# A change to a kernel

A Trainium2 kernel in raw Bass. Each change is traced through the code before it is run; then its result is given, and at the end why.

## The inputs

The reference program's inputs, by name, type and shape:

~~~text
L0_attn_x: float32 [1, 2048, 128]
L0_attn_ln_gamma: float32 [128]
L0_attn_ln_beta: float32 [128]
L0_attn_w_qkv: float32 [128, 384]
L0_attn_b_qkv: float32 [384]
L0_attn_w_out: float32 [128, 128]
L0_attn_b_out: float32 [128]
L0_ffn_ln1_g: float32 [128]
L0_ffn_ln1_b: float32 [128]
L0_ffn_ln2_g: float32 [128]
L0_ffn_ln2_b: float32 [128]
L0_ffn_Wq: float32 [128, 128]
L0_ffn_bq: float32 [128]
L0_ffn_Wk: float32 [128, 128]
L0_ffn_bk: float32 [128]
L0_ffn_Wv: float32 [128, 128]
L0_ffn_bv: float32 [128]
L0_ffn_Wo: float32 [128, 128]
L0_ffn_bo: float32 [128]
L0_ffn_Wr: float32 [128, 8]
L0_ffn_br: float32 [8]
L0_ffn_e_w1: float32 [8, 128, 512]
L0_ffn_e_b1: float32 [8, 512]
L0_ffn_e_w2: float32 [8, 512, 128]
L0_ffn_e_b2: float32 [8, 128]
L1_attn_W_in: float32 [128, 256]
L1_attn_conv_w: float32 [256, 1, 4]
L1_attn_conv_b: float32 [256]
L1_attn_W_x: float32 [256, 40]
L1_attn_W_dt: float32 [8, 256]
L1_attn_b_dt: float32 [256]
L1_attn_A_log: float32 [256, 16]
L1_attn_D: float32 [256]
L1_attn_W_out: float32 [256, 128]
L1_ffn_weight: float32 [128, 128]
L1_ffn_alpha: float32 [1]
L1_ffn_bias: float32 [128]
L2_attn_Wq: float32 [128, 128]
L2_attn_bq: float32 [128]
L2_attn_Wk: float32 [128, 128]
L2_attn_bk: float32 [128]
L2_attn_Wv: float32 [128, 128]
L2_attn_bv: float32 [128]
L2_attn_Wo: float32 [128, 128]
L2_attn_bo: float32 [128]
L2_attn_orf: float32 [32, 8]
L2_ffn_rW1: float32 [64, 128]
L2_ffn_rb1: float32 [64]
L2_ffn_ln_g: float32 [64]
L2_ffn_ln_b: float32 [64]
L2_ffn_rW2: float32 [8, 64]
L2_ffn_rb2: float32 [8]
L2_ffn_qW: float32 [8, 128, 128]
L2_ffn_qb: float32 [8, 128]
L2_ffn_kW: float32 [8, 128, 128]
L2_ffn_kb: float32 [8, 128]
L2_ffn_vW: float32 [8, 128, 128]
L2_ffn_vb: float32 [8, 128]
L2_ffn_oW: float32 [8, 128, 128]
L2_ffn_ob: float32 [8, 128]
L3_attn_conv_w: float32 [4, 1, 128]
L3_attn_conv_b: float32 [128]
L3_attn_Wp: float32 [128, 128]
L3_attn_bp: float32 [128]
L3_attn_Ws: float32 [128, 64]
L3_attn_bs: float32 [64]
L3_attn_A_log: float32 [64]
L3_attn_dt_log: float32 [64]
L3_attn_Wo: float32 [64, 128]
L3_attn_bo: float32 [128]
L3_ffn_W_router: float32 [128, 4]
L3_ffn_W1: float32 [4, 128, 512]
L3_ffn_b1: float32 [4, 512]
L3_ffn_Wo: float32 [512, 128]
L3_ffn_bo: float32 [128]
L3_ffn_ln_gamma: float32 [128]
L3_ffn_ln_beta: float32 [128]
~~~

## The kernel

This version passes the check below. Parts that the changes do not touch are left out, as marked.

~~~python
import concourse.bass as bass
from concourse import mybir
from contextlib import ExitStack
import numpy as np
F32 = mybir.dt.float32
BF16 = mybir.dt.bfloat16
ALU = mybir.AluOpType
ACT = mybir.ActivationFunctionType
X = mybir.AxisListType.X
P = 128
T = 2048
NT = T // P
# ... lines 13 to 15 left out
NPAIR = H // 2
# ... lines 17 to 22 left out
MASKED = -1e30
class Chain:
    def __init__(self, eng, sem):
        self.eng, self.sem, self.n = eng, sem, 0
# ... lines 27 to 33 left out
        sb = self.sb
# ... lines 35 to 45 left out
        self.identb = sb(ctx, "identity_bf16", [P, P], BF16)
        self.ps = ctx.enter_context(nc.psum_tensor("psum", [P, 8, 512], F32))
    def sb(self, ctx, name, shape, dtype):
        return ctx.enter_context(self.nc.sbuf_tensor(f"{self.layer}{name}", shape, dtype))
    def sem(self, name):
        s = self.nc.alloc_semaphore(name=f"{self.layer}{name}")
        self.sems.append(s)
        return s
# ... lines 54 to 74 left out
        last = v.bn_stats(c.moments[:, t, :], src[:, t, :])
    link(last)
    for t in range(NT):
        last = v.bn_aggr(c.mean_var[:, t, :], c.moments[:, t, :])
# ... lines 79 to 83 left out
        last = v.tensor_scalar(dst[:, t, :], src[:, t, :], c.mean_var[:, t, 0:1], c.rstd[:, t:t + 1], ALU.subtract, ALU.mult)
# ... lines 85 to 93 left out
        ins = c.nc.tensor.transpose(c.ps[:, bank0 + t // 4, (t % 4) * P:(t % 4 + 1) * P], src[:, t, :], c.ident[:, :])
# ... lines 95 to 101 left out
        ins = c.nc.tensor.matmul(c.ps[:, bank0 + t // 4, (t % 4) * P:(t % 4 + 1) * P],
                                 srcT[:, t * P:(t + 1) * P], w, start=True, stop=True)
# ... lines 104 to 129 left out
        sb, nc = c.sb, c.nc
# ... lines 131 to 133 left out
        self.kx = sb(ctx, "k_parts", [P, 2, NPAIR, T], BF16)
        self.v = sb(ctx, "v_and_ones", [P, 2, NT, H, HD + 1], F32)
        self.q = sb(ctx, "q_parts", [P, 3, NPAIR, P], BF16)
        self.prob = c.qk[:, :, :].rearrange("p a (b j k q) -> p (a b) j k q", b=2, j=2, k=2)
        self.mx = sb(ctx, "chunk_max", [P, H, NC], F32)
        self.negm = sb(ctx, "minus_max", [P, H], F32)
        self.rest = sb(ctx, "minus_max_rest", [P, 4, 4], F32)
# ... lines 141 to 147 left out
        self.ones = sb(ctx, "ones_rows", [3, T], BF16)
        self.wp = sb(ctx, "w_head_order", [P, 2, P], F32)
        self.q_dram = nc.dram_tensor(f"{c.layer}q_rows_dram", [2, NPAIR, HD, NR, T], BF16, kind="Internal").ap()
        self.k_rows_dram = nc.dram_tensor(f"{c.layer}k_rows_dram", [2, NPAIR, HD, NR, T], BF16, kind="Internal").ap()
        self.k_dram = nc.dram_tensor(f"{c.layer}k_parts_dram", [8, 2, NPAIR, HD, NR, T], BF16, kind="Internal").ap()
# ... lines 153 to 155 left out
        self.c, self.at, self.buffers = c, at, buffers
        self.filled, self.ones_set = c.sem("attn_filled"), c.sem("attn_ones_set")
    def gpsimd(self):
        g, at = self.c.nc.gpsimd, self.at
# ... lines 160 to 162 left out
    def wait(self, eng):
        eng.wait_ge(self.filled, self.FILLS)
# ... lines 165 to 168 left out
    def place(self, sp, k):
        ones = self.at.ones[:, :].unsqueeze(1).to_broadcast([3, NPAIR, T])
        for j in range(2):
            sp.dma_start(self.at.kx[64 * j + ROWS:64 * j + ROWS + 3, k, :, :], ones).then_inc(self.ones_set, 16)
# ... lines 173 to 192 left out
    def steps(self, tile):
        return tile // 2 + 1 if self.causal else NT // 2
# ... lines 195 to 202 left out
class Ring:
    BANK0, BANKS = 4, 3
    def __init__(self, span, lead, tiles, routed):
        self.span, self.lead, self.late = span, lead, 2 if span.causal else 1
        self.tiles, self.routed = tiles, routed
        self.orders = [self.fills(i) for i in range(tiles + 1)]
        self.size = len(self.orders[1])
        self.base = [self.size - len(self.orders[0]) if routed else 0]
# ... lines 211 to 216 left out
    def due(self, i, s):
        steps = self.span.steps(i)
# ... lines 219 to 226 left out
        if self.routed and s in (14, 17):
# ... lines 228 to 231 left out
    def fills(self, i):
        if i == self.tiles:
            return [(0, 0), (0, 1), "out", "turn", "proj"] if self.routed else ["out"]
        steps = 4 * self.span.steps(i)
# ... lines 236 to 241 left out
    def place(self, i, name):
        return self.orders[i].index(name)
    def number(self, i, n):
        return self.base[i] + n if isinstance(i, int) else i * self.size + n
    def bank(self, i, n):
        return self.BANK0 + (self.base[i] + n if isinstance(i, int) else n) % self.BANKS
    def free_when(self, i, n):
        return self.number(i, n + 1)
    def read_when(self, i, n):
        return self.number(i, n + 1 + self.BANKS)
def share(n, u, steps):
    return range(u * n // steps, (u + 1) * n // steps)
def attention_loop(c, at, lead, tri=None, routed=None, keys_placed=None):
    nc = c.nc
    G = 4
    tiles = routed.tiles if routed else NT
    span = Span(tri is not None)
    ring = Ring(span, lead, tiles, routed is not None)
    SLOTS = 3
# ... lines 261 to 279 left out
    def kx(tile):
# ... lines 281 to 286 left out
    s2_ready, s2_read, pv_done = c.sem("attn_s2_ready"), c.sem("attn_s2_read"), c.sem("attn_pv_done")
# ... lines 288 to 291 left out
    if routed:
        k_loaded = [[c.sem(f"attn_k_loaded{k}{g}") for g in range(G)] for k in range(2)]
# ... lines 294 to 299 left out
    QL = 16 * (2 * NR if routed else 2)
# ... lines 301 to 306 stand in the diff
            def load_q(tile):
                slot, loaded = tile % SLOTS, q_loaded[tile % 2]
# ... lines 309 to 409 left out
        def _(pool):
            g_ = nc.gpsimd
# ... lines 412 to 418 left out
            def same(dst, src):
                ones = at.one[:, :] if len(src.shape) == 2 else at.one[:, :].unsqueeze(2)
                return g_.tensor_tensor(dst, src, ones.to_broadcast(list(src.shape)), ALU.mult)
            def split(src, parts, rest, link, ready):
# ... lines 423 to 425 left out
                g_.tensor_tensor(parts[2], rest, parts[1], ALU.subtract).then_inc(ready, 1)
            link = Link()
            def split_max(g, tile):
                pool.wait_ge(negm_ready, tile * G + (g + 1))
# ... lines 430 to 433 left out
            if routed:
                for k in range(2):
                    if k:
                        pool.wait_ge(q_loaded[0], QL)
                    pool.wait_ge(first_q_copied, k + 1)
# ... lines 439 to 459 stand in the diff
                        split_q()
# ... lines 461 to 468 left out
            if routed:
                for k in range(2):
                    pool.wait_ge(routed.gathered[k], (done + (1 if k else 3)) * 8)
        @block.tensor
        def _(pe):
            def first_pass(g, unit, tile, halves=(0, 1)):
                chunks = span.chunks(tile)
                pp, chunk = unit // chunks, unit % chunks
# ... lines 477 to 486 left out
                diagonal = tri is not None and chunk == chunks - 1
                if 1 in halves:
                    pe.wait_ge(s1_read, span.max_base(tile) + (n + 1))
# ... lines 490 to 498 left out
            def second_pass(s, halves, i):
                steps = span.steps(i)
                g, u = s // steps, s % steps
# ... lines 502 to 531 stand in the diff
                            m = 2 * pp + j
                            last = nc.tensor.matmul(oT[32 * m:32 * m + HD + 1, g * P:(g + 1) * P], vx(i)[:, kt, 4 * g + m, :],
                                                    at.prob[:, s % 4, j, kk, pp * P:(pp + 1) * P], start=kt == 0, stop=u == steps - 1 and kt == kts[-1])
# ... lines 535 to 538 left out
            def turn_out(i, n):
                pe.wait_ge(s2_read, ring.free_when(i, n))
# ... lines 541 to 579 left out
            def causal_tile(i):
                steps = span.steps(i)
                last_step = G * steps - 1
                for s in range(G * steps):
# ... lines 584 to 594 left out
                    if s == 0 and i > 0:
                        before = G * span.steps(i - 1) - 1
# ... lines 597 to 796 left out
        attention_loop(c, at, 3, keys_placed=keys_placed)
        attention_out(c, w_out, b_out, c.n, then_into_x=True)
def attention_layer(c, at, loads, norms, wq, wk, wv, bq, bk, bv, fixed):
# ... lines 800 to 803 left out
    q_psum, k_psum, v_psum = c.sem("q_psum"), c.sem("k_psum"), c.sem("v_psum")
    v_ready = c.sem("v_ready")
    hi_ready, rest_ready, mid_ready, lo_ready = ([c.sem(f"{n}_ready{m}") for m in "kq"] for n in ("hi", "rest", "mid", "lo"))
    k_stored, q_stored, keys_placed = c.sem("k_stored"), c.sem("q_stored"), [c.sem(f"keys_placed{g}") for g in range(NPAIR // 2)]
    ps = c.ps
    def free(v):
        return v.rearrange("p t d -> p (t d)").bitcast(BF16)
    parts = ((at.hi[:, :], at.mid[:, :], at.lo[:, :]),
             (free(c.a[:, 0:NT // 2, :]), free(c.a[:, NT // 2:, :]), at.q[:, 0:2, :, :].rearrange("p k a q -> p (k a q)")))
    rest = (c.kT, c.qT)
# ... lines 814 to 909 left out
        link(c.nc.vector.tensor_tensor(into[:, sl, :], into[:, sl, :], c.ps[:, bank0 + b, :].rearrange("p (t d) -> p t d", t=4), ALU.add))
# ... lines 911 to 930 stand in the diff
    E = 8
# ... lines 932 to 963 left out
def l0_router(c, ctx, ins, E, mix, bias):
    nc = c.nc
    ps = c.ps
    with ExitStack() as rctx:
# ... lines 968 to 975 left out
        h_ready, hT_psum, hT_ready, drawn = c.sem("r_h_ready"), c.sem("r_hT_psum"), c.sem("r_hT_ready"), c.sem("r_order_drawn")
        b1_psum, b1_ready, lg_psum, shifted, exp_ready = (c.sem("r_" + n) for n in ("b1_psum", "b1_ready", "lg_psum", "shifted", "exp_ready"))
        mix_ready, mixT_psum, mixT_ready, b2_psum = (c.sem("r_" + n) for n in ("mix_ready", "mixT_psum", "mixT_ready", "b2_psum"))
# ... lines 979 to 1050 left out
    ps = c.ps
    F = 4
    K = 2 * NC
# ... lines 1054 to 1140 left out
    def vector(self, dve, link, eps=1e-5):
# ... lines 1142 to 1150 left out
    link(c.nc.scalar.activation(magnitude, x, ACT.Abs, bias=bias))
    link(c.nc.scalar.activation(magnitude, magnitude, ACT.Exp, scale=-1.0))
# ... lines 1153 to 1157 left out
    ps = c.ps
# ... lines 1159 to 1296 left out
        for row, dst in zip((n, n + self.n_states), self.buffers[k]):
            eng.dma_start(dst, self.dram[row:row + 1, half * self.HALF:(half + 1) * self.HALF].to_broadcast([P, self.HALF])).then_inc(self.loaded[k], 16)
    def wait(self, eng, m):
        k = m % len(self.buffers)
        eng.wait_ge(self.loaded[k], (m // len(self.buffers) + 1) * 32)
        return self.buffers[k]
def mamba_scan(c, ctx, rows, DS, a, dvec, delta, dx, xv):
    nc = c.nc
    ps = c.ps
    TH, S, AHEAD = rows.HALF, 2 * DS, len(rows.buffers)
# ... lines 1307 to 1384 left out
    ps = c.ps
# ... lines 1386 to 1389 left out
        ones, thr = c.sb(ctx, "ones", [P, P], F32), c.sb(ctx, "threshold", [P, 3], F32)
        norm = NormBlock(c)
        w_loaded, chain, sums_ready, total_psum, w_ready, wT_psum, wT_ready, y_psum = (c.sem(n) for n in (
            "w_loaded", "chain", "sums_ready", "total_psum", "w_ready", "wT_psum", "wT_ready", "y_psum"))
# ... lines 1394 to 1430 left out
def l2_performer(c, ins):
    nc = c.nc
    c.layer = "l2a_"
    M, G, EPS = 32, 4, 1e-6
    W = 4 * (HD + 1)
    ps = c.ps
# ... lines 1437 to 1621 left out
class Routed:
    def __init__(self, c, ctx, E, K):
        nc, sb = c.nc, c.sb
        self.E = E
        self.tiles = K * T // P - 1 + E
        self.listed = self.tiles + 2
        self.least = K * T // P + 1
# ... lines 1629 to 1635 stand in the diff
        self.turned = sb(ctx, "turned_heads_and_tokens", [P, 2, P], F32)
# ... lines 1637 to 1667 stand in the diff
    QUARTERS = 4
    with ExitStack() as ctx:
# ... lines 1670 to 1673 left out
        probs, masked, sel, mix, tmp = (c.sb(ctx, n, [P, NT, E], F32) for n in ("probs", "masked", "selected", "mix", "tmp"))
        choice = c.sb(ctx, "choice", [P, K, NT, E], F32)
        best = c.sb(ctx, "best", [P, K, NT], F32)
# ... lines 1677 to 1692 stand in the diff
        hT, mixT = c.qk[0:W, 1, :], c.qk[0:E, 0, :]
        rest = c.b[:, :, :].rearrange("p t d -> p (t d)")
        scratch = at.kx[:, 1].rearrange("p a t -> p (a t)").bitcast(F32)
# ... lines 1696 to 1712 stand in the diff
                        (b2[:, :], row_view(ins["L2_ffn_rb2"], E)), (ob[:, :], ins["L2_ffn_ob"])]
        ROUTER_LOADS = 16 * len(router_loads)
        DRAWN = E + NT + 3
        def per_token(s, width):
            return s.unsqueeze(2).to_broadcast([P, NT, width])
        def per_column(s, width):
            return s.unsqueeze(1).to_broadcast([P, NT, width])
        with nc.Block() as block:
            @block.sync
            def _(sp):
                def store_part(e, which):
                    n = len(range(NR)[ROWS_OF_K[which]])
                    for j in range(2):
                        sp.dma_start(at.k_dram[e, j, :, :, ROWS_OF_K[which], :].rearrange("p d n t -> (p d) n t"),
                                     parts[e % 2][which][64 * j:64 * j + 64, :].unsqueeze(1).to_broadcast([64, n, T])).then_inc(parts_stored[e % 2], 16)
                def store_expert(e):
                    sp.wait_ge(hi_ready, 4 * e + 4)
                    store_part(e, 0)
# ... lines 1731 to 1741 stand in the diff
                    sp.dma_start(w[:, 0, n, :], ins[f"L2_ffn_{m}W"][0]).then_inc(w_loaded, 16)
                sp.dma_start(b_rows[:, 0, :], ins["L2_ffn_kb"]).then_inc(b_loaded, 16)
                sp.dma_start(b_rows[:, 1, :], ins["L2_ffn_qb"]).then_inc(b_loaded, 16)
# ... lines 1745 to 1759 stand in the diff
                    sp.wait_ge(parts_stored[k], 96 * (E // 2))
            @block.gpsimd
            def _(pool):
                fixed.gpsimd()
                draw_order(c, pool, order, E, drawn)
                for t in range(NT):
# ... lines 1766 to 1799 stand in the diff
                def turn_weights(e):
# ... lines 1801 to 1804 left out
                    if e > 2:
                        pe.wait_ge(wT_ready, 3 * e)
# ... lines 1807 to 1809 left out
                def project_keys(e):
                    pe.wait_ge(wT_ready, 3 * e + 3)
                    pe.wait_ge(rest_ready, 4 * e)
                    project_channels(c, wT[:, e, 0, :], c.nT, 0, k_psum)
                def project_values(e, quarters):
                    for q in quarters:
# ... lines 1816 to 1821 stand in the diff
                                                    start=True, stop=True)
                        last.then_inc(v_psum, 1)
# ... lines 1824 to 1840 left out
                def add_out_bias(k):
# ... lines 1842 to 1846 left out
                    last.then_inc(ob_psum, 1)
# ... lines 1848 to 1857 left out
                pe.wait_ge(norm.nT_ready, NC)
# ... lines 1859 to 1867 stand in the diff
                for k in range(NC):
# ... lines 1869 to 1879 left out
                pe.wait_ge(drawn, DRAWN)
                pe.wait_ge(sel_ready, 1)
# ... lines 1882 to 1888 stand in the diff
                pe.wait_ge(of_tile_ready, 1)
                nc.tensor.transpose(ps[0:1, 7, 0:P], of_tile[:, :], c.ident[:, :]).then_inc(of_tile_psum, 1)
# ... lines 1891 to 1893 left out
                pe.wait_ge(of_tile_read, 1)
                for k in range(NC):
                    turn_mix(k)
                project_values(5, range(QUARTERS))
# ... lines 1898 to 1908 stand in the diff
                    bank = min(4 + e, 6)
                    act.wait_ge(wT_psum, e + 1)
                    nc.scalar.activation(split_pairs(wT[:, e, 0, :]), pair_order(ps[:, bank, P:2 * P]), ACT.Copy).then_inc(wT_ready, 1)
                    nc.scalar.activation(wT[:, e, 1:3, :].rearrange("p n d -> p (n d)"), ps[:, bank, 2 * P:4 * P], ACT.Copy).then_inc(wT_ready, 1)
                    nc.scalar.activation(split_heads(w_q[:, e, 0:P]), head_order(ps[:, bank, 0:P]), ACT.Copy).then_inc(wT_ready, 1)
                def keys_hi(e):
                    if e >= 2:
                        act.wait_ge(parts_stored[e % 2], 96 * (e // 2))
                    for n in range(NC):
                        act.wait_ge(k_psum, 4 * e + n + 1)
                        nc.scalar.activation(parts[e % 2][0][:, n * 512:(n + 1) * 512], ps[:, n, :], ACT.Identity, bias=bk[:, e:e + 1]).then_inc(hi_ready, 1)
# ... lines 1920 to 1970 left out
            def _(dve):
                v = nc.vector
                link = Chain(dve, chain)
                def keys_rest(e):
                    dve.wait_ge(mid_ready, e)
                    dve.wait_ge(lo_ready, e)
                    for b in range(NC):
                        dve.wait_ge(hi_ready, 4 * e + b + 1)
# ... lines 1979 to 1987 stand in the diff
                    for q in quarters:
                        n = QUARTERS * e + q
                        dve.wait_ge(v_psum, n + 1)
                        v.tensor_tensor(at.v[:, e % 2, 4 * q:4 * q + 4, :, 0:HD], ps[:, 4 + n % 2, :].rearrange("p (t h d) -> p t h d", t=4, h=H),
                                        bv[:, e, :].rearrange("p (h d) -> p h d", h=H).unsqueeze(1).to_broadcast([P, 4, H, HD]), ALU.add).then_inc(v_ready, 1)
                norm.vector(dve, link)
# ... lines 1994 to 2013 stand in the diff
                keys_rest(1)
                values(1, range(QUARTERS))
                dve.wait_ge(lg_psum, 1)
                link(v.tensor_tensor(masked[:, :, :], ps[:, 7, 0:NT * E].rearrange("p (t e) -> p t e", e=E), per_column(b2[:, :], E), ALU.add))
# ... lines 2018 to 2030 stand in the diff
                keys_rest(3)
                link(v.tensor_tensor(total[:, :], best[:, 0, :], best[:, 1, :], ALU.add))
                link(v.reciprocal(tie[:, :], total[:, :]))
                for k in range(K):
                    link(v.tensor_tensor(gate[:, k, :], best[:, k, :], tie[:, :], ALU.mult))
                link(v.tensor_tensor(mix[:, :, :], choice[:, 0], per_token(gate[:, 0, :], E), ALU.mult))
# ... lines 2037 to 2047 stand in the diff
                link(v.tensor_tensor(end[:, :], offset[:, NT - 1, :], counts[:, NT - 1, :], ALU.add))
                link(v.tensor_tensor(more[:, :, :], end[:, :].unsqueeze(2).to_broadcast([P, E, NT]),
# ... lines 2050 to 2054 left out
                link(v.tensor_tensor(end[:, :], first[:, :], tiles_of[:, :], ALU.add))
                link(v.tensor_scalar(passed[:, :], end[:, :], index, None, ALU.is_le))
# ... lines 2057 to 2094 stand in the diff
    gathered, added = [c.sem(f"c_gathered{n}") for n in range(NT // B)], c.sem("c_added")
    y = (c.a, c.b)
    with nc.Block() as block:
        @block.gpsimd
        def _(pool):
            for t in range(NT):
                for k in range(2):
                    nc.gpsimd.indirect_dma_start(out=y[k][:, t, :], out_offset=None, in_=rt.y_dram.rearrange("i p d -> (i p) d"),
                                                 in_offset=bass.IndirectOffsetOnAxis(ap=y_row[:, k, t:t + 1], axis=0)).then_inc(gathered[t // B], 16)
# ... lines 2104 to 2115 left out
    ps = c.ps
# ... lines 2117 to 2196 left out
def l3_ffn(c, ins, out):
    nc = c.nc
    c.layer = "l3f_"
    E, F = 4, 4
    NPART, STEP = 3, 32
    K = NPART * STEP
    ps = c.ps
# ... lines 2204 to 2214 left out
        w_loaded, b1_loaded, experts_loaded, chain, drawn = (c.sem(n) for n in ("w_loaded", "b1_loaded", "experts_loaded", "chain", "drawn"))
# ... lines 2216 to 2417 left out
    arrays, ins = {}, {}
# ... lines 2419 to 2421 left out
        ins[name] = nc.dram_tensor(f"in_{name}_dram", a.shape, _mybir.dt.from_np(a.dtype), kind="ExternalInput").ap()
# ... lines 2423 to 2429 left out
~~~

## The check

Each version is built for the chip and then run in the instruction-level simulator with its race detector on. The run must end, and the outputs must be finite and agree with the reference within bounds. A version can fail by a data race, a semaphore race, a deadlock, NaN or inf, wrong values, a read of memory that it has not written, or a refusal by the build. The simulator fills memory that was never written with NaN and refuses most reads of bytes that still belong to an earlier tile.

## Change 1, to the kernel above

~~~diff
--- before.py
+++ after.py
@@ -301,6 +301,8 @@
     KL = 16 * 2 * 2
     ML = 16 * 2
     VL = KL
+    if tri is not None:
+        masked = c.sem("attn_masked")
     with nc.Block() as block:
         @block.sync
         def _(sp):
@@ -439,21 +441,28 @@
                     split_q()
             for g in range(lead):
                 split_max(g, 0)
+            def mask_keys(i, g):
+                s = (g + 1) * span.steps(i) - 1
+                kk = i % 2
+                for j in range(2):
+                    pool.wait_ge(s2_read, ring.read_when(i, ring.place(i, (s, j))))
+                    block = at.prob[:, s % 4, j, kk, :].rearrange("p (a q) -> p a q", a=2)
+                    g_.affine_select(out=block, in_=block, compare_op=ALU.is_ge, fill=0.0, base=0, pattern=[[0, 2], [1, P]],
+                                     channel_multiplier=-1).then_inc(masked, 1)
             def divided(i):
                 pool.wait_ge(rden_ready, i)
                 dst = c.heads[:, 0:1, :] if routed else c.heads[:, i:i + 1, :]
                 g_.tensor_tensor(dst.rearrange("p a (h d) -> p (a h) d", d=HD), at.out[:, :, 0:HD],
                                  at.rden[:, :].unsqueeze(2).to_broadcast([P, H, HD]), ALU.mult).then_inc(heads_ready, 1)
             def whole_tile(i):
-                if routed:
-                    routed.load_index(pool, i + 2, i % 2)
                 for g in range(G):
                     group, tile = first_pass_of(i, g)
+                    if tri is not None:
+                        mask_keys(i, g)
                     if tri is None and g == 1 and i > 0:
                         divided(i)
                     if routed and g == 0:
-                        pool.wait_ge(routed.list_loaded, i * 16 + 48)
-                        routed.gather(pool, i % 2)
+                        routed.gather(pool, i + 2)
                     if routed and g == 2:
                         pool.wait_ge(q_loaded[(i + 1) % 2], ((i + 1) // 2 + 1) * QL)
                         pool.wait_ge(s2_read, ring.read_when(i, ring.place(i, "q")))
@@ -502,30 +511,26 @@
                 if u == 0 and 0 in halves:
                     pe.wait_ge(max_loaded[g], i * ML + ML)
                 kts = span.key_tiles(i, u)
-                diagonal = tri is not None and i in kts
                 place = [ring.place(i, (s, j)) for j in range(2)]
                 for j in halves:
                     pe.wait_ge(s2_read, ring.free_when(i, place[j]))
                 for kk, kt in enumerate(kts):
                     for pp in range(2):
                         pair = 2 * g + pp
-                        opening, closing = kk == 0 and pp == 0, kt == kts[-1] and pp == 1
+                        closing = kt == kts[-1] and pp == 1
                         for j in halves:
                             last = nc.tensor.matmul(c.ps[:, ring.bank(i, place[j]), (2 * kk + pp) * P:(2 * kk + pp + 1) * P],
                                                     kx(i)[64 * j:64 * j + ROWS + 3, pair, kt * P:(kt + 1) * P],
                                                     at.q[64 * j:64 * j + ROWS + 3, i % SLOTS, pair, :],
-                                                    start=opening or not diagonal, stop=not diagonal)
-                            if closing and not diagonal:
+                                                    start=True, stop=True)
+                            if closing:
                                 last.then_inc(s2_ready, 1)
-                if diagonal:
-                    kk = len(kts) - 1
-                    for j in halves:
-                        nc.tensor.matmul(c.ps[:, ring.bank(i, place[j]), 2 * kk * P:(2 * kk + 2) * P], c.identb[:, :],
-                                         tri.key[:, :].unsqueeze(1).to_broadcast([P, 2, P]), start=False, stop=True).then_inc(s2_ready, 1)
             def weighted_values(s, i):
                 steps = span.steps(i)
                 g, u = s // steps, s % steps
                 kts = span.key_tiles(i, u)
+                if tri is not None and i in kts:
+                    pe.wait_ge(masked, (i * G + g + 1) * 2)
                 for kk, kt in enumerate(kts):
                     for pp in range(2):
                         for j in range(2):
@@ -911,20 +916,16 @@
 class DiagonalMask:
     def __init__(self, c, ctx):
         self.query = c.sb(ctx, "mask_by_query", [P, P], BF16)
-        self.key = c.sb(ctx, "mask_by_key", [P, P], BF16)
         nc = c.nc
         drawn = c.sem("mask_drawn")
         with nc.Block() as block:
             @block.gpsimd
             def _(pool):
                 nc.gpsimd.memset(self.query[:, :], 0.0).then_inc(drawn, 1)
-                nc.gpsimd.memset(self.key[:, :], 0.0).then_inc(drawn, 1)
-                pool.wait_ge(drawn, 2)
+                pool.wait_ge(drawn, 1)
                 nc.gpsimd.affine_select(out=self.query[:, :], in_=self.query[:, :], compare_op=ALU.is_ge, fill=MASKED,
                                         base=0, pattern=[[-1, P]], channel_multiplier=1).then_inc(drawn, 1)
-                nc.gpsimd.affine_select(out=self.key[:, :], in_=self.key[:, :], compare_op=ALU.is_ge, fill=MASKED,
-                                        base=0, pattern=[[1, P]], channel_multiplier=-1).then_inc(drawn, 1)
-                pool.wait_ge(drawn, 4)
+                pool.wait_ge(drawn, 2)
 def l0_ffn(c, at, ins):
     nc = c.nc
     c.layer = "l0f_"
@@ -1629,7 +1630,7 @@
         self.rounds = sb(ctx, "rounds", [1, 1], mybir.dt.int32)
         self.expert_of = sb(ctx, "expert_of_tile", [1, self.listed], mybir.dt.int32)
         self.q = sb(ctx, "gathered_tokens", [P, 2, P], F32)
-        self.index = sb(ctx, "gathered_index", [P, 2], mybir.dt.uint32)
+        self.index = sb(ctx, "token_of_tile_row", [P, self.listed], mybir.dt.uint32)
         self.qparts = sb(ctx, "gathered_q_parts", [P, 3, P], BF16)
         self.qT = sb(ctx, "gathered_qT", [P, P], F32)
         self.qrest = sb(ctx, "gathered_q_rest", [P, P], F32)
@@ -1637,31 +1638,26 @@
         self.w_q_now = sb(ctx, "w_q_now", [P, 2, P + 1], F32)
         self.y = sb(ctx, "y", [P, P], F32)
         self.w_out_now = sb(ctx, "w_out_now", [P, P], F32)
-        self.list_loaded, self.gathered = c.sem("rt_list_loaded"), [c.sem(f"rt_gathered{k}") for k in range(2)]
-        self.list_dram = nc.dram_tensor("query_list_dram", [self.listed, P], mybir.dt.uint32, kind="Internal").ap()
+        self.gathered = [c.sem(f"rt_gathered{k}") for k in range(2)]
         self.n_dram = nc.dram_tensor("normalised_tokens_dram", [T, P], F32, kind="Internal").ap()
         self.w_q_dram = nc.dram_tensor("expert_w_q_dram", [E, P, P + 1], F32, kind="Internal").ap()
         self.v_dram = nc.dram_tensor("expert_v_dram", [E, P, NT, H, HD + 1], F32, kind="Internal").ap()
         self.w_out_dram = nc.dram_tensor("expert_w_out_dram", [E, P, P], F32, kind="Internal").ap()
         self.y_dram = nc.dram_tensor("expert_y_dram", [self.tiles + 1, P, P], F32, kind="Internal").ap()
-    def load_index(self, pool, tile, k):
-        pool.dma_start(self.index[:, k:k + 1], self.list_dram[bass.ds(tile, 1)].rearrange("a (p b) -> (a p) b", b=1)).then_inc(self.list_loaded, 16)
-    def gather(self, pool, k):
-        pool.indirect_dma_start(out=self.q[:, k, :], out_offset=None, in_=self.n_dram[:, :],
-                                in_offset=bass.IndirectOffsetOnAxis(ap=self.index[:, k:k + 1], axis=0)).then_inc(self.gathered[k], 16)
+    def gather(self, pool, tile):
+        pool.indirect_dma_start(out=self.q[:, tile % 2, :], out_offset=None, in_=self.n_dram[:, :],
+                                in_offset=bass.IndirectOffsetOnAxis(ap=self.index[:, tile:tile + 1], axis=0)).then_inc(self.gathered[tile % 2], 16)
 def l2_ffn(c, at, ins, fixed):
     c.layer = "l2f_"
     E, K = 8, 2
     with ExitStack() as ctx:
         rt = Routed(c, ctx, E, K)
         gate = c.sb(ctx, "gate", [P, K, NT], F32)
-        slot = c.sb(ctx, "slot", [P, K, NT], mybir.dt.uint32)
-        row = c.sb(ctx, "row", [P, NT], mybir.dt.uint32)
         y_row = c.sb(ctx, "y_row", [P, K, NT], mybir.dt.uint32)
-        l2_front(c, at, ins, rt, gate, slot, row, y_row, fixed)
+        l2_front(c, at, ins, rt, gate, y_row, fixed)
         attention_loop(c, at, 3, routed=rt)
         l2_collect(c, rt, gate, y_row)
-def l2_front(c, at, ins, rt, gate, slot, row, y_row, fixed):
+def l2_front(c, at, ins, rt, gate, y_row, fixed):
     nc, ps = c.nc, c.ps
     E, K = rt.E, 2
     W = P // 2
@@ -1677,16 +1673,17 @@
         tie, total = c.sb(ctx, "tie", [P, NT], F32), c.sb(ctx, "total", [P, NT], F32)
         order, edge = c.sb(ctx, "order", [P, E], F32), c.sb(ctx, "edge", [P, NT], F32)
         before, ones = c.sb(ctx, "before", [P, P], F32), c.sb(ctx, "ones", [P, P], F32)
-        ranks, offset = c.sb(ctx, "ranks", [P, 2 * P + 1], F32), c.sb(ctx, "tile_offset", [P, NT, E], F32)
+        ranks, offset = c.sb(ctx, "ranks", [P, 3 * P + 1], F32), c.sb(ctx, "tile_offset", [P, NT, E], F32)
         more, tiles_of = c.sb(ctx, "more", [P, E, NT], F32), c.sb(ctx, "tiles_of", [P, E], F32)
         first, end = c.sb(ctx, "first_tile", [P, E], F32), c.sb(ctx, "end_tile", [P, E], F32)
         many = c.sb(ctx, "many", [P, 2], F32)
         passed, of_tile = c.sb(ctx, "passed", [P, E], F32), c.sb(ctx, "of_tile", [P, 1], F32)
-        where = c.sb(ctx, "where", [P, NT], F32)
+        where, tile_of = c.sb(ctx, "where", [P, K, NT], F32), c.sb(ctx, "tile_of", [P, K, NT], F32)
+        edges, at_row = c.sb(ctx, "tile_edges", [P, rt.listed + 1], F32), c.sb(ctx, "row_less_128", [P, P], F32)
+        token = c.sb(ctx, "token", [P, NT], F32)
         b_rows, b_order = c.sb(ctx, "b_kq_rows", [E, 2, P], F32), c.sb(ctx, "b_kq_order", [E, 2, P], F32)
         bk, w_q = c.sb(ctx, "b_k", [P, E], F32), c.sb(ctx, "w_and_b_q", [P, E, P + 1], F32)
         blank_y = c.sb(ctx, "blank_y", [P, P], F32)
-        blank = c.sb(ctx, "blank_list", [rt.listed, P], mybir.dt.uint32)
         parts = ((at.hi, at.mid, at.lo), [c.sb(ctx, f"other_{n}", [P, T], BF16) for n in ("hi", "mid", "lo")])
         h = c.qk[:, 0, 0:T // 2].rearrange("p (t w) -> p t w", w=W)
         hh = c.qk[:, 0, T // 2:T].rearrange("p (t w) -> p t w", w=W)
@@ -1696,17 +1693,24 @@
         w = scratch[:, 0:4 * E * P].rearrange("p (e n d) -> p e n d", e=E, n=4)
         wT = scratch[:, 4 * E * P:7 * E * P].rearrange("p (e n d) -> p e n d", e=E, n=3)
         bv = scratch[:, 7 * E * P:8 * E * P].rearrange("p (e d) -> p e d", e=E)
+        spare = at.kx[:, 0].rearrange("p a t -> p (a t)").bitcast(F32)
+        PASSED, CHOSEN = K * NT * P, K * NT * (P + rt.listed + 1)
+        in_row = spare[:, 0:PASSED].rearrange("p (k t q) -> p k t q", k=K, t=NT)
+        reached = spare[:, PASSED:CHOSEN].rearrange("p (k t n) -> p k t n", k=K, t=NT)
+        in_tile = spare[:, CHOSEN:CHOSEN + K * NT * rt.listed].rearrange("p (k t n) -> p k t n", k=K, t=NT)
         used = rt.least + 1
         norm = NormBlock(c)
         (w_loaded, all_w_loaded, rw_loaded, b_loaded, bv_loaded, drawn, chain, b_ordered, rw_psum, rw_ready, wT_psum, wT_ready,
          h_psum, h_added, hvar_ready, hstd_ready, h_ready, hT_psum, hT_ready, lg_psum, shifted, exp_ready, sel_ready, rank_psum,
-         mix_ready, mixT_psum, mixT_ready, slots_ready, of_tile_ready, of_tile_psum, of_tile_read, ob_psum, ob_added) = (c.sem("r_" + n) for n in (
+         mix_ready, mixT_psum, mixT_ready, of_tile_ready, of_tile_psum, of_tile_read,
+         in_tile_ready, in_row_ready, index_psum, index_ready, ob_psum, ob_added) = (c.sem("r_" + n) for n in (
              "w_loaded", "all_w_loaded", "rw_loaded", "b_loaded", "bv_loaded", "drawn", "chain", "b_ordered", "rw_psum", "rw_ready", "wT_psum", "wT_ready",
              "h_psum", "h_added", "hvar_ready", "hstd_ready", "h_ready", "hT_psum", "hT_ready", "lg_psum", "shifted", "exp_ready", "sel_ready", "rank_psum",
-             "mix_ready", "mixT_psum", "mixT_ready", "slots_ready", "of_tile_ready", "of_tile_psum", "of_tile_read", "ob_psum", "ob_added"))
-        (k_psum, hi_ready, rest_ready, mid_ready, lo_ready, v_psum, v_ready, o_stored, n_stored, blanked, y_blanked, scattered) = (
+             "mix_ready", "mixT_psum", "mixT_ready", "of_tile_ready", "of_tile_psum", "of_tile_read",
+             "in_tile_ready", "in_row_ready", "index_psum", "index_ready", "ob_psum", "ob_added"))
+        (k_psum, hi_ready, rest_ready, mid_ready, lo_ready, v_psum, v_ready, o_stored, n_stored, blanked, y_blanked) = (
             c.sem("p_" + n) for n in ("k_psum", "hi_ready", "rest_ready", "mid_ready", "lo_ready", "v_psum", "v_ready", "o_stored", "n_stored",
-                                      "blanked", "y_blanked", "scattered"))
+                                      "blanked", "y_blanked"))
         parts_stored, v_stored = ([c.sem(f"p_{n}_stored{k}") for k in range(2)] for n in ("parts", "v"))
         router_loads = [(w1[:, :], ins["L2_ffn_rW1"]), (w2[:, :], ins["L2_ffn_rW2"]), (b1[:, :], row_view(ins["L2_ffn_rb1"], W)),
                         (g1[:, :], column(ins["L2_ffn_ln_g"])), (g0[:, :], column(ins["L2_ffn_ln_b"])),
@@ -1731,11 +1735,14 @@
                     sp.wait_ge(wT_ready, 3 * e + 3)
                     sp.dma_start(rt.w_out_dram[e], wT[:, e, 2, :]).then_inc(o_stored, 16)
                     sp.dma_start(rt.w_q_dram[e], w_q[:, e, :]).then_inc(o_stored, 16)
+                    sp.wait_ge(mid_ready, e + 1)
+                    store_part(e, 1)
                     sp.wait_ge(v_ready, QUARTERS * (e + 1))
                     sp.dma_start(rt.v_dram[e].rearrange("p t h d -> p (t h d)"),
                                  at.v[:, e % 2].rearrange("p t h d -> p (t h d)")).then_inc(v_stored[e % 2], 16)
-                    sp.wait_ge(mid_ready, e + 1)
-                    store_part(e, 1)
+                    if e == E - 1:
+                        sp.wait_ge(o_stored, 32 * E)
+                        fixed.place(sp, 1)
                     sp.wait_ge(lo_ready, e + 1)
                     store_part(e, 2)
                 for n, m in enumerate("qkvo"):
@@ -1745,15 +1752,15 @@
                 for n, m in enumerate("qkvo"):
                     sp.dma_start(w[:, 1:E, n, :], ins[f"L2_ffn_{m}W"][1:E].rearrange("e p d -> p e d")).then_inc(all_w_loaded, 16)
                 sp.dma_start(bv[:, :, :], ins["L2_ffn_vb"].rearrange("(a e) d -> a e d", a=1).to_broadcast([P, E, P])).then_inc(bv_loaded, 16)
-                fixed.wait(sp)
-                fixed.place(sp, 0)
                 sp.wait_ge(norm.n_ready, NC)
                 sp.dma_start(rt.n_dram[:, :].rearrange("(t p) d -> p t d", p=P), c.n[:, :, :]).then_inc(n_stored, 16)
                 sp.wait_ge(rw_ready, 4)
                 for e in range(E):
+                    if e == E - 1:
+                        fixed.wait(sp)
+                        sp.wait_ge(index_ready, 1)
+                        fixed.place(sp, 0)
                     store_expert(e)
-                sp.wait_ge(o_stored, 32 * E)
-                fixed.place(sp, 1)
                 fixed.sync_end(sp)
                 for k in range(2):
                     sp.wait_ge(v_stored[k], 16 * (E // 2))
@@ -1766,34 +1773,23 @@
                     nc.gpsimd.memset(edge[:, t:t + 1], float(P * t)).then_inc(drawn, 1)
                 nc.gpsimd.memset(ones[:, :], 1.0).then_inc(drawn, 1)
                 nc.gpsimd.memset(before[:, :], 1.0).then_inc(drawn, 1)
-                nc.gpsimd.memset(blank[:, :], 0).then_inc(blanked, 1)
                 nc.gpsimd.memset(blank_y[:, :], 0.0).then_inc(blanked, 1)
                 pool.wait_ge(drawn, DRAWN - 1)
                 nc.gpsimd.affine_select(out=before[:, :], in_=before[:, :], compare_op=ALU.is_gt, fill=0.0, base=0,
                                         pattern=[[1, P]], channel_multiplier=-1).then_inc(drawn, 1)
-                pool.wait_ge(blanked, 2)
+                pool.wait_ge(blanked, 1)
                 pool.dma_start(rt.y_dram[used:].rearrange("i p d -> p i d"),
                                blank_y[:, :].unsqueeze(1).to_broadcast([P, rt.tiles + 1 - used, P])).then_inc(y_blanked, 16)
                 pool.dma_start(rt.y_dram[0], blank_y[:, :]).then_inc(y_blanked, 16)
-                pool.dma_start(rt.list_dram[:, :], blank[:, :]).then_inc(scattered, 16)
-                for e in range(E // 2):
+                for e in range(E):
                     pool.wait_ge(rest_ready, 4 * e + 4)
                     pool.wait_ge(mid_ready, e + 1)
                     nc.gpsimd.tensor_tensor(parts[e % 2][2][:, :], rest, parts[e % 2][1][:, :], ALU.subtract).then_inc(lo_ready, 1)
-                pool.wait_ge(scattered, 16)
-                pool.wait_ge(slots_ready, 1)
-                for t in range(NT):
-                    for k in range(K):
-                        nc.gpsimd.indirect_dma_start(out=rt.list_dram.rearrange("i (p a) -> (i p) a", a=1),
-                                                     out_offset=bass.IndirectOffsetOnAxis(ap=slot[:, k, t:t + 1], axis=0),
-                                                     in_=row[:, t:t + 1], in_offset=None).then_inc(scattered, 16)
-                pool.wait_ge(scattered, 16 * (1 + K * NT))
-                for k in range(2):
-                    rt.load_index(pool, k, k)
-                pool.wait_ge(rt.list_loaded, 32)
-                pool.wait_ge(n_stored, 16)
-                for k in range(2):
-                    rt.gather(pool, k)
+                    if e == E - 2:
+                        pool.wait_ge(index_ready, 1)
+                        pool.wait_ge(n_stored, 16)
+                        for k in range(2):
+                            rt.gather(pool, k)
                 pool.wait_ge(y_blanked, 32)
             @block.tensor
             def _(pe):
@@ -1816,6 +1812,8 @@
                         n = QUARTERS * e + q
                         if n >= 2:
                             pe.wait_ge(v_ready, n - 1)
+                        elif n == 1:
+                            pe.wait_ge(wT_ready, 6)
                         for t in range(4):
                             tile = 4 * q + t
                             last = nc.tensor.matmul(ps[:, 4 + n % 2, t * P:(t + 1) * P], c.nT[:, tile * P:(tile + 1) * P], wT[:, e, 1, :],
@@ -1859,9 +1857,10 @@
                 project_keys(0)
                 pe.wait_ge(rw_ready, 4)
                 project_hidden(0)
+                project_values(0, range(2))
                 pe.wait_ge(h_added, 1)
                 project_hidden(1)
-                project_values(0, range(QUARTERS))
+                project_values(0, range(2, QUARTERS))
                 turn_weights(2)
                 project_keys(1)
                 pe.wait_ge(h_ready, 1)
@@ -1882,7 +1881,8 @@
                 chosen = sel[:, :, :].rearrange("p t e -> p (t e)")
                 nc.tensor.matmul(ps[:, 7, 0:P], before[:, :], chosen, start=True, stop=True)
                 nc.tensor.matmul(ps[:, 7, P:2 * P], ones[:, :], chosen, start=True, stop=True)
-                nc.tensor.matmul(ps[:, 7, 2 * P:2 * P + 1], before[:, :], ones[:, 0:1], start=True, stop=True).then_inc(rank_psum, 1)
+                nc.tensor.matmul(ps[:, 7, 2 * P:3 * P], ones[:, :], before[:, :], start=True, stop=True)
+                nc.tensor.matmul(ps[:, 7, 3 * P:3 * P + 1], before[:, :], ones[:, 0:1], start=True, stop=True).then_inc(rank_psum, 1)
                 project_values(3, range(QUARTERS))
                 turn_weights(5)
                 project_keys(4)
@@ -1898,11 +1898,19 @@
                 turn_weights(7)
                 project_keys(6)
                 pe.wait_ge(mixT_ready, NC)
+                pe.wait_ge(in_tile_ready, K)
+                for k in range(K):
+                    pe.wait_ge(in_row_ready, k + 1)
+                    for t in range(NT):
+                        last = nc.tensor.matmul(ps[:, 7, 0:rt.listed], in_row[:, k, t, :], in_tile[:, k, t, :],
+                                                start=k == 0 and t == 0, stop=k == K - 1 and t == NT - 1)
+                last.then_inc(index_psum, 1)
+                project_values(6, range(QUARTERS))
+                project_keys(7)
+                pe.wait_ge(index_ready, 1)
                 for q in range(QUARTERS):
+                    project_values(7, (q,))
                     add_out_bias(q)
-                    project_values(6, (q,))
-                project_keys(7)
-                project_values(7, range(QUARTERS))
             @block.scalar
             def _(act):
                 def copy_weights(e):
@@ -1979,9 +1987,6 @@
                         chunk = slice(b * 512, (b + 1) * 512)
                         v.scalar_tensor_tensor(rest[:, chunk], ps[:, b, :], bk[:, e:e + 1], parts[e % 2][0][:, chunk],
                                                ALU.add, ALU.subtract).then_inc(rest_ready, 1)
-                def keys_lo(e):
-                    dve.wait_ge(mid_ready, e + 1)
-                    v.tensor_tensor(parts[e % 2][2][:, :], rest, parts[e % 2][1][:, :], ALU.subtract).then_inc(lo_ready, 1)
                 def values(e, quarters):
                     if e >= 2:
                         dve.wait_ge(v_stored[e % 2], 16 * (e // 2))
@@ -1994,20 +1999,20 @@
                 dve.wait_ge(rw_ready, 4)
                 keys_rest(0)
                 dve.wait_ge(rw_loaded, ROUTER_LOADS)
+                dve.wait_ge(bv_loaded, 16)
+                fixed.wait(dve)
                 for b in range(2):
                     dve.wait_ge(h_psum, b + 1)
                     v.tensor_tensor(h[:, 8 * b:8 * b + 8, :], ps[:, 7, :].rearrange("p (t w) -> p t w", w=W),
                                     b1[:, :].unsqueeze(1).to_broadcast([P, 8, W]), ALU.add).then_inc(h_added, 1)
                     dve.wait_ge(h_added, b + 1)
+                    values(0, (2 * b, 2 * b + 1))
                 link(v.tensor_reduce(total[:, :], h, X, ALU.add))
                 link(v.tensor_scalar(tie[:, :], total[:, :], 1.0 / W, None, ALU.mult))
                 link(v.tensor_tensor(h, h, per_token(tie[:, :], W), ALU.subtract))
                 link(v.tensor_tensor(hh, h, h, ALU.mult))
                 link(v.tensor_reduce(tie[:, :], hh, X, ALU.add))
                 v.tensor_scalar(total[:, :], tie[:, :], 1.0 / W, 1e-5, ALU.mult, ALU.add).then_inc(hvar_ready, 1)
-                dve.wait_ge(bv_loaded, 16)
-                fixed.wait(dve)
-                values(0, range(QUARTERS))
                 dve.wait_ge(hstd_ready, 1)
                 link(v.reciprocal(tie[:, :], total[:, :]))
                 v.tensor_tensor(h, h, per_token(tie[:, :], W), ALU.mult).then_inc(h_ready, 1)
@@ -2018,13 +2023,13 @@
                 link(v.tensor_reduce(tie[:, :], masked[:, :, :], X, ALU.max))
                 v.tensor_tensor(probs[:, :, :], masked[:, :, :], per_token(tie[:, :], E), ALU.subtract).then_inc(shifted, 1)
                 keys_rest(2)
+                values(2, range(QUARTERS))
                 dve.wait_ge(exp_ready, 1)
                 link(v.tensor_reduce(total[:, :], probs[:, :, :], X, ALU.add))
                 link(v.reciprocal(tie[:, :], total[:, :]))
                 link(v.tensor_tensor(probs[:, :, :], probs[:, :, :], per_token(tie[:, :], E), ALU.mult))
                 dve.wait_ge(drawn, DRAWN)
                 top_choice(c, v, link, probs[:, :, :], best[:, 0, :], tie[:, :], order[:, :], choice[:, 0], E)
-                values(2, range(QUARTERS))
                 link(v.scalar_tensor_tensor(masked[:, :, :], choice[:, 0], MASKED, probs[:, :, :], ALU.mult, ALU.add))
                 top_choice(c, v, link, masked[:, :, :], best[:, 1, :], tie[:, :], order[:, :], choice[:, 1], E)
                 v.tensor_tensor(sel[:, :, :], choice[:, 0], choice[:, 1], ALU.add).then_inc(sel_ready, 1)
@@ -2037,11 +2042,11 @@
                 link(v.tensor_tensor(tmp[:, :, :], choice[:, 1], per_token(gate[:, 1, :], E), ALU.mult))
                 v.tensor_tensor(mix[:, :, :], mix[:, :, :], tmp[:, :, :], ALU.add).then_inc(mix_ready, 1)
                 dve.wait_ge(rank_psum, 1)
-                link(v.tensor_copy(ranks[:, :], ps[:, 7, 0:2 * P + 1]))
+                link(v.tensor_copy(ranks[:, :], ps[:, 7, 0:3 * P + 1]))
                 values(3, range(QUARTERS))
                 rank = ranks[:, 0:P].rearrange("p (t e) -> p t e", e=E)
                 counts = ranks[:, P:2 * P].rearrange("p (t e) -> p t e", e=E)
-                index = ranks[:, 2 * P:2 * P + 1]
+                along, index = ranks[:, 2 * P:3 * P], ranks[:, 3 * P:3 * P + 1]
                 link(v.memset(offset[:, 0, :], 0.0))
                 for t in range(1, NT):
                     link(v.tensor_tensor(offset[:, t, :], offset[:, t - 1, :], counts[:, t - 1, :], ALU.add))
@@ -2057,38 +2062,44 @@
                 link(v.tensor_reduce(of_tile[:, :], passed[:, :], X, ALU.add))
                 v.tensor_scalar(of_tile[:, :], of_tile[:, :], float(E - 1), None, ALU.min).then_inc(of_tile_ready, 1)
                 keys_rest(4)
-                link(v.tensor_scalar(row[:, :], edge[:, :], index, None, ALU.add))
+                link(v.tensor_scalar(token[:, :], edge[:, :], index, None, ALU.add))
+                link(v.tensor_scalar(edges[:, :], along[:, 0:rt.listed + 1], float(P), None, ALU.mult))
+                link(v.tensor_scalar(at_row[:, :], along, -float(P), None, ALU.add))
                 link(v.tensor_scalar(first[:, :], first[:, :], float(P), None, ALU.mult))
                 link(v.tensor_tensor(offset[:, :, :], offset[:, :, :], per_column(first[:, :], E), ALU.add))
                 link(v.tensor_tensor(offset[:, :, :], offset[:, :, :], rank, ALU.add))
                 for k in range(K):
                     link(v.tensor_tensor(tmp[:, :, :], choice[:, k], offset[:, :, :], ALU.mult))
-                    link(v.tensor_reduce(where[:, :], tmp[:, :, :], X, ALU.add))
-                    link(v.tensor_scalar(y_row[:, k, :], where[:, :], float(P), None, ALU.add))
-                    link(v.tensor_copy(slot[:, k, :], where[:, :]))
-                v.memset(many[:, 0:1], float(rt.least // 2)).then_inc(slots_ready, 1)
-                dve.wait_ge(slots_ready, 1)
-                keys_lo(4)
+                    link(v.tensor_reduce(where[:, k, :], tmp[:, :, :], X, ALU.add))
+                    link(v.tensor_scalar(y_row[:, k, :], where[:, k, :], float(P), None, ALU.add))
                 values(4, range(QUARTERS))
                 dve.wait_ge(of_tile_psum, 1)
                 v.tensor_copy(rt.expert_of[:, :], ps[0:1, 7, 0:rt.listed]).then_inc(of_tile_read, 1)
                 keys_rest(5)
+                for k in range(K):
+                    link(v.tensor_tensor(reached[:, k], per_token(where[:, k, :], rt.listed + 1), per_column(edges[:, :], rt.listed + 1), ALU.is_ge))
+                    link(v.tensor_reduce(tile_of[:, k, :], reached[:, k], X, ALU.add))
+                    link(v.scalar_tensor_tensor(where[:, k, :], tile_of[:, k, :], -float(P), where[:, k, :], ALU.mult, ALU.add))
+                    link(v.tensor_tensor(in_tile[:, k], reached[:, k, :, 0:rt.listed], reached[:, k, :, 1:rt.listed + 1], ALU.subtract))
+                    v.tensor_tensor(in_tile[:, k], in_tile[:, k], per_token(token[:, :], rt.listed), ALU.mult).then_inc(in_tile_ready, 1)
+                values(5, range(QUARTERS))
+                for k in range(K):
+                    v.tensor_tensor(in_row[:, k], per_token(where[:, k, :], P), per_column(at_row[:, :], P), ALU.is_equal).then_inc(in_row_ready, 1)
+                link(v.memset(many[:, 0:1], float(rt.least // 2)))
                 for n in range(rt.least // 2, rt.tiles // 2):
                     link(v.tensor_scalar(many[:, 1:2], end[:, E - 1:E], 2.0 * n + 1.0, None, ALU.is_gt))
                     link(v.tensor_tensor(many[:, 0:1], many[:, 0:1], many[:, 1:2], ALU.add))
                 link(v.tensor_copy(rt.rounds[:, :], many[0:1, 0:1]))
-                keys_lo(5)
-                values(5, range(QUARTERS))
                 keys_rest(6)
+                dve.wait_ge(index_psum, 1)
+                v.tensor_copy(rt.index[:, :], ps[:, 7, 0:rt.listed]).then_inc(index_ready, 1)
+                values(6, range(QUARTERS))
+                keys_rest(7)
                 for q in range(QUARTERS):
+                    values(7, (q,))
                     dve.wait_ge(ob_psum, q + 1)
                     sl = slice(4 * q, 4 * q + 4)
                     v.tensor_tensor(c.x[:, sl, :], c.x[:, sl, :], ps[:, 7, :].rearrange("p (t d) -> p t d", t=4), ALU.add).then_inc(ob_added, 1)
-                    values(6, (q,))
-                keys_lo(6)
-                keys_rest(7)
-                values(7, range(QUARTERS))
-                keys_lo(7)
 def l2_collect(c, rt, gate, y_row):
     nc = c.nc
     B = 2
~~~

### Trace

1. Hunks in order.
- Semaphore `masked` is added for `tri`.
- Pool gets `mask_keys`. `whole_tile` loses `load_index` and its list wait, and calls `gather(pool, i + 2)`.
- PE `second_pass` loses the masking matmul, and `weighted_values` waits on `masked`.
- `DiagonalMask` loses `key`.
- `rt.index` becomes [128, 41], and the DRAM list goes away.
- New tiles: wider `ranks`, `where`, `tile_of`, `edges`, `at_row`, `token`. New views lie in `at.kx[:, 0]`.
- SP moves `place` and the middle-part store. Pool takes every `lo`.
- PE splits `project_values(0)`, adds an index matmul group in bank 7 and reorders its tail. DVE follows.

2. Mask geometry. The removed `key` mask kept elements with pattern `[[1, P]]` and multiplier -1, that is query minus key >= 0. The new select uses `pattern=[[0, 2], [1, P]]` with the same multiplier, on a block [128, 2, 128], and fills 0.0 after the exponential. The old code masked block `kk = len(kts) - 1`. At i = 0 the single key tile gives 0, at i = 7 the pair (6, 7) gives 1, and at i = 15 it is 1, so `kk = i % 2` matches. The step `(g + 1) * steps - 1` is the group's last. Could a future key overflow the exponential? The row maximum still uses `query`, so a large positive difference is possible, but any finite value is replaced by 0.0 before the weighted sum and before the ones column sums it. No fault appears.

3. Mask ordering. `read_when` is `number(i, n + 1 + BANKS)`, and `free_when` is the same without the three banks, so the threshold names the read of that fill. Is the read also the write of `prob`? The ACT lines are left out; `read_when` is the only visible gate for a consumer of a fill. `masked` rises by 2 for each (i, g). PE waits for `(i * G + g + 1) * 2`: 2 at (0, 0), 64 at (7, 3) and 128 at (15, 3). Pool issues them in that order, so no later group can meet an earlier count. The slot `s % 4` is freed only after the weighted sum, which now follows the mask.

4. Can the new Pool wait close a cycle? At tile 0 there are four steps, and the weights of step 0 are used two steps on. Pool runs `mask_keys(0, 0)` on the first exponential, then the next `split_max`, then `mask_keys(0, 1)`. That split needs a first pass that PE works on ahead by `lead`, not one behind the masked sum. At a middle tile the same distance holds, and at the last group nothing remains ahead. The exact interleave in `causal_tile` is left out; the printed parts show no back edge.

5. PE bank use. Each quarter of the bank is now one matmul with `start=True, stop=True`. The Trainium skill's PSUM page says `first_mm` clears bits and not data; nothing accumulates here, so four starts in one bank lose nothing. `DiagonalMask` waits 1 after one memset and 2 after one select. Both counts agree.

6. The list by matmul. `ones` against `before` gives column j the count of k < j, so `along[j] = j`. The bank holds 385 of 512 columns. `edges` is 0, 128, ..., 5248 with 42 entries. For `where` = 300, `reached` holds three ones, `tile_of` is 3, and `where` becomes -84. `at_row[44]` is -84, so row 44 of tile 2 is selected, and 2 * 128 + 44 = 300. `in_tile` is 1 at n = 2, times `token`. `y_row` is computed from `where` before that rewrite, under `link`. The product sums at most one token below 2048 in each cell; unclaimed cells are 0, as the blank list gave.

7. Space in `kx[:, 0]`. Eight pairs times 2048 BF16 make 8192 fp32. `in_row` takes 4096, `reached` ends at 5440, and `in_tile` ends at 5440 + 1312 = 6752. It fits. Does `place(sp, 0)` overwrite it early? SP now waits `index_ready` first, and that copy follows `index_psum`, which follows all 32 matmuls. SP's earlier `place` is gone, so no second writer remains.

8. `place(sp, 1)` moved into expert 7, over `scratch`. By then SP has passed `mid_ready` 8 (project_keys(7) is done), `v_ready` 32 (`wT` values and `bv` are read) and `o_stored` 256 = 32 * 8. Those cover the last printed readers.

9. Pool `lo`. For e = 0, 3 and 7, `rest_ready` 4e + 4 and `mid_ready` e + 1 cover both inputs. The overwritten `lo` buffer was stored before `keys_hi(e)` passed `parts_stored`. `keys_rest(e)` waits `lo_ready` e. At e = 6 the subtraction comes before the `index_ready` wait, so `keys_rest(7)` finds 7.

10. Deadlock around the index. DVE: `keys_rest(5)`, both `in_tile`, `values(5)`, both `in_row`, `keys_rest(6)`, `index_psum`. PE: `project_values(5)`, `project_keys(6)`, then the group. `project_keys(6)` needs `rest_ready` 24 from `keys_rest(5)`. `keys_hi(6)` needs expert 4 stored, and SP waits on `index_ready` only before expert 7. `values(6)` then feeds store 6, and `project_keys(7)` needs `rest_ready` 28. The tail alternates quarter and bias on both engines. No cycle shows.

11. The early half. `project_values(0, range(2))` uses banks 4 and 5. Bank 4 is released by `wT_ready` 3, waited for in `project_keys(0)`, and bank 5 by the new wait for 6. PE then waits `h_added` 1, which DVE gives before `values(0, (0, 1))`. For n = 2, `v_ready` 1 follows. `fixed.wait(dve)` and `bv_loaded` moved ahead of the first use. `values(2)` moves earlier and needs only expert 0's stored values, which SP reaches after `mid_ready` 1.

12. Bank 7. The index group starts after `mixT_ready` and after `of_tile_read`. `add_out_bias` starts after `index_ready`. No other start falls inside the open group in the printed lines.

13. The gather. `self.index[:, tile:tile + 1]` is sliced by `i + 2`, which in the routed loop may be a runtime value; `load_index` used `bass.ds(tile, 1)`. `% 2` on `i` already chose list entries, as `q_loaded[(i + 1) % 2]` does, so the parity resolves. Whether the plain slice is accepted as an offset operand is not shown, and the Trainium skill does not say. All 41 columns are written and tile + 2 reaches at most 40. The removed `list_loaded` wait guarded only the index.

14. Weighing. No count, bank or order fails in the printed lines. The riskiest new access is DVE's use of `kx[:, 0]`, closed by `sp.wait_ge(index_ready, 1)` before `fixed.place(sp, 0)`. The remaining doubt is the runtime slice of `rt.index`, which would be a build refusal. The forecast is a pass.

Verdict before the run: it passes the check (chance of passing: 70 in 100).

### Result

The version passed the check.

## Why change 1 passed

A near version failed with a data race:

~~~text
PsumBankConflict: PSUM bank conflict (core 0): PE WRITE(psum) and the earlier Activation READ(psum) both use PSUM bank 5, partitions 0-31, and nothing orders them: the earlier instruction is Activation instruction #2208 and engine PE is only synchronized with Activation instructions through #2205.
Prior Instruction I-31753 : ACT Activation out=[dt.float32@l2f_w_and_b_q_set+129:[[1032, 128], [1, 128]]] in=[dt.float32@psum_set+2560:[[4096, 128], [1, 16], [16, 8]], 0, 1, 0] func=ActivationFunctionType.Copy  update:S[l2f_r_wT_ready]++1
[cut]
~~~

From that version to this one:

~~~diff
--- before.py
+++ after.py
@@ -1813,4 +1813,6 @@
                         if n >= 2:
                             pe.wait_ge(v_ready, n - 1)
+                        elif n == 1:
+                            pe.wait_ge(wT_ready, 6)
                         for t in range(4):
                             tile = 4 * q + t
@@ -2084,4 +2086,5 @@
                 for k in range(K):
                     v.tensor_tensor(in_row[:, k], per_token(where[:, k, :], P), per_column(at_row[:, :], P), ALU.is_equal).then_inc(in_row_ready, 1)
+                link(v.memset(many[:, 0:1], float(rt.least // 2)))
                 for n in range(rt.least // 2, rt.tiles // 2):
                     link(v.tensor_scalar(many[:, 1:2], end[:, E - 1:E], 2.0 * n + 1.0, None, ALU.is_gt))
~~~

The easiest place to break is PSUM bank 5. Moving `project_values(0, range(2))` ahead of `pe.wait_ge(h_added, 1)` lets PE write `4 + n % 2`, so bank 5 at n = 1. `copy_weights(1)` reads the same bank, since `min(4 + e, 6)` is 5 at e = 1.

The near version's message names the read: `psum_set+2560` is 5 * 512, and the output `w_and_b_q_set+129` is expert 1. That is the third copy, the one into `w_q`. PE was ordered only through #2205, while this copy is #2208. `project_keys(0)` waits for `wT_ready` 3, which covers only expert 0's copies; the wait for `norm.nT_ready` before it ends at #2205, just ahead of expert 1's copies.

`pe.wait_ge(wT_ready, 6)` covers three copies for each of experts 0 and 1. The Trainium skill's PSUM page states the rule: two engines on one bank and quadrant must be ordered, whatever the address, and the chip raises an error instead of stalling.

In the kernel before the change, all of `project_values(0)` stood after the `h_added` wait. DVE gives that after `keys_rest(0)`, which waits for `hi_ready` 4; that likely covered the copies, though the scalar order is left out.

The near version also lacked `link(v.memset(many[:, 0:1], float(rt.least // 2)))`; by the printed code `many` would then be read unwritten (the message shown does not report it). The old memset left with `slots_ready`.

The trace in hindsight. The deciding step is 11: "bank 5 by the new wait for 6". The weighing in step 14 ranked `kx[:, 0]` above it, and no step checked where `many` is now initialised.

Step 11 is false in "needs only expert 0's stored values": `values(2)` also waits for `v_psum` 9 to 12, for n = 8 to 11. No deadlock came of it.

Steps 2, 3 and 4 rested partly on left-out lines: `key_tiles`, the Activation reads and the interleave in `causal_tile`. The result shows that the plain slice of `self.index` builds, with `i` a Python int in the routed loop; step 13's doubt, of a runtime slice, does not arise. It also shows no deadlock at the mask in the simulator; neither point says anything about the chip.

To carry over. When matmuls move ahead of a wait, find for each PSUM bank they write the last other-engine read and the semaphore count that orders it. When a block goes, look for the new home of any initialising memset that carried its semaphore.
